# A change to a kernel

A Trainium2 kernel in Tile. Each change is traced through the code before it is run; then its result is given, and at the end why.

## The inputs

From the reference program:

~~~python
kernel_name = 'mk_recurrent_d1_jaxref_r4_19e06c'
def setup_inputs(seed: int=0):
    np.random.seed(seed)
    _w = jnp.asarray
    def _L0_attn_setup():
        import jax, jax.numpy as jnp
        import numpy as np
        EMBED_DIM = 256
        NUM_HEADS = 16
        CONTEXT = 250
        MAX_PERIOD = 10000.0
        HEAD_DIM = EMBED_DIM // NUM_HEADS
        def _apply_rope(q, k):
            B, H, T, D = q.shape
            ds = jnp.arange(D // 2, dtype=jnp.float32)
            freqs = jnp.exp(ds * (-np.log(MAX_PERIOD) * 2.0 / D))
            ts = jnp.arange(T, dtype=jnp.float32)
            ang = ts[:, None] * freqs[None, :]
            cos = jnp.cos(ang)
            sin = jnp.sin(ang)
            def rot(x):
                xr = x.reshape(B, H, T, D // 2, 2)
                xa, xb = (xr[..., 0], xr[..., 1])
                ya = xa * cos - xb * sin
                yb = xa * sin + xb * cos
                return jnp.stack([ya, yb], axis=-1).reshape(B, H, T, D)
            return (rot(q), rot(k))
        key = jax.random.key(seed)
        k1, k2, k3 = jax.random.split(key, 3)
        B, T = (2, 512)
        query = jax.random.normal(k1, (B, T, EMBED_DIM), jnp.float32)
        in_proj_w = jax.random.normal(k2, (3 * EMBED_DIM, EMBED_DIM), jnp.float32) * EMBED_DIM ** (-0.5)
        out_proj_w = jax.random.normal(k3, (EMBED_DIM, EMBED_DIM), jnp.float32) * EMBED_DIM ** (-0.5)
        return {'query': query, 'in_proj_w': in_proj_w, 'out_proj_w': out_proj_w}
    _L0_attn_in = _L0_attn_setup()
    def _L0_ffn_setup():
        import jax, jax.numpy as jnp
        import numpy as np
        import math
        D_IN = 256
        FEATURES = (1024, 1024, 256)
        BATCH, SEQ = (8, 512)
        def _conn_dense(kernel_bool, x):
            w = jnp.where(kernel_bool, jnp.float32(1.0), jnp.float32(-1.0))
            return x @ w
        key = jax.random.key(seed)
        kx, kk0, kk1, kk2 = jax.random.split(key, 4)
        x = jax.random.normal(kx, (BATCH, SEQ, D_IN), dtype=jnp.float32)
        k0 = jax.random.randint(kk0, (2 * D_IN, FEATURES[0]), 0, 2).astype(jnp.bool_)
        k1 = jax.random.randint(kk1, (FEATURES[0], FEATURES[1]), 0, 2).astype(jnp.bool_)
        k2 = jax.random.randint(kk2, (FEATURES[1], FEATURES[2]), 0, 2).astype(jnp.bool_)
        s0 = jnp.asarray(1.0 / math.sqrt(2 * D_IN), dtype=jnp.float32)
        s1 = jnp.asarray(1.0 / math.sqrt(FEATURES[0]), dtype=jnp.float32)
        s2 = jnp.asarray(1.0 / math.sqrt(FEATURES[1]), dtype=jnp.float32)
        return {'x': x, 'k0': k0, 'k1': k1, 'k2': k2, 's0': s0, 's1': s1, 's2': s2}
    _L0_ffn_in = _L0_ffn_setup()
    _d = {'L0_attn_query': _L0_attn_in['query'], 'L0_attn_in_proj_w': _L0_attn_in['in_proj_w'], 'L0_attn_out_proj_w': _L0_attn_in['out_proj_w'], 'L0_ffn_k0': _L0_ffn_in['k0'], 'L0_ffn_k1': _L0_ffn_in['k1'], 'L0_ffn_k2': _L0_ffn_in['k2'], 'L0_ffn_s0': _L0_ffn_in['s0'], 'L0_ffn_s1': _L0_ffn_in['s1'], 'L0_ffn_s2': _L0_ffn_in['s2']}
    _x0 = _d['L0_attn_query']
    _d['L0_attn_query'] = jax.random.normal(jax.random.fold_in(jax.random.key(seed), 1), (8, 512, 256), dtype=_x0.dtype)
    del _x0
    return _d
~~~

## The kernel

This version passes the check below.

~~~python
import heapq
import itertools
from contextlib import ExitStack
import concourse.bass as bass
import concourse.tile as tile
from concourse import mybir
from concourse.bass import ds, ts
from concourse.masks import make_identity
from concourse._compat import with_exitstack
F32 = mybir.dt.float32
F32R = mybir.dt.float32r
U8 = mybir.dt.uint8
AF = mybir.ActivationFunctionType
ALU = mybir.AluOpType
HEADS = 16
CONTEXT = 250
MAX_PERIOD = 10000.0
EPS = 1e-5
MASKED = -1e30
LEAST, MOST = 1e-20, 1e30
@with_exitstack
def tile_attention_times_gated_ffn(
    ctx: ExitStack,
    tc: tile.TileContext,
    x: bass.AP,
    w_qkv: bass.AP,
    w_o: bass.AP,
    k0: bass.AP,
    k1: bass.AP,
    k2: bass.AP,
    s: bass.AP,
    rope: bass.AP,
    out: bass.AP,
):
    nc = tc.nc
    P = 128
    B, T, E = x.shape
    H = HEADS
    D = E // H
    NT = T // P
    EC = E // P
    F0, F1 = k0.shape[1], k1.shape[1]
    NF0, NF1 = F0 // P, F1 // P
    SEEN = (CONTEXT + P) // 2 * 2
    WIN = 3 * P
    NG = H // 4
    assert CONTEXT <= 2 * P and D == 16 and EC == 2 and NT == 4 and NG == 4
    const = ctx.enter_context(tc.tile_pool(name="const", bufs=1))
    xpool = ctx.enter_context(tc.tile_pool(name="xpool", bufs=3))
    one = ctx.enter_context(tc.tile_pool(name="one", bufs=1))
    stacks = ctx.enter_context(tc.tile_pool(name="stacks", bufs=2))
    turned = ctx.enter_context(tc.tile_pool(name="turned", bufs=1))
    work = ctx.enter_context(tc.tile_pool(name="work", bufs=2))
    small = ctx.enter_context(tc.tile_pool(name="small", bufs=4))
    hpool = ctx.enter_context(tc.tile_pool(name="hpool", bufs=1))
    dram = ctx.enter_context(tc.tile_pool(name="dram", bufs=2, space=bass.MemoryType.DRAM))
    PSUM = bass.MemoryType.PSUM
    ps_s = ctx.enter_context(tc.tile_pool(name="ps_s", bufs=2, space=PSUM))
    ps_o = ctx.enter_context(tc.tile_pool(name="ps_o", bufs=1, space=PSUM))
    ps_m = ctx.enter_context(tc.tile_pool(name="ps_m", bufs=3, space=PSUM))
    xs = {}
    def load_x(b, t):
        xs[b, t] = xpool.tile([P, E], F32, tag=f"x{t}", name=f"x_{b}_{t}")
        nc.sync.dma_start(xs[b, t], x[b, ts(t, P), :])
    raw = ctx.enter_context(ExitStack())
    raw_pool = raw.enter_context(tc.tile_pool(name="raw", bufs=1))
    s_sb = const.tile([P, 3], F32, name="s_sb")
    wqkv_sb = const.tile([P, EC, 3 * E], F32, name="wqkv_sb")
    wo_sb = const.tile([P, EC, E], F32, name="wo_sb")
    rope_sb = const.tile([P, 2, T], F32, name="rope_sb")
    kb0 = raw_pool.tile([P, 2 * EC, F0], U8, name="kb0")
    kb1 = raw_pool.tile([P, NF0, F1], U8, name="kb1")
    kb2 = raw_pool.tile([P, NF1, E], U8, name="kb2")
    nc.scalar.dma_start(s_sb, s.partition_broadcast(P))
    nc.scalar.dma_start(kb0, k0.rearrange("(c p) f -> p c f", p=P))
    for t in range(NT):
        load_x(0, t)
    nc.scalar.dma_start(wqkv_sb, w_qkv.rearrange("(c p) f -> p c f", p=P))
    nc.sync.dma_start(rope_sb, rope.rearrange("i p t -> p i t"))
    nc.sync.dma_start(kb1, k1.rearrange("(c p) f -> p c f", p=P))
    nc.sync.dma_start(kb2, k2.rearrange("(c p) f -> p c f", p=P))
    nc.sync.dma_start(wo_sb, w_o.rearrange("(c p) f -> p c f", p=P))
    ident = const.tile([P, P], F32, name="ident")
    make_identity(nc, ident)
    ones = const.tile([P, 1], F32, name="ones")
    nc.gpsimd.memset(ones, 1.0)
    minus_half = const.tile([P, NT], F32, name="minus_half")
    nc.gpsimd.memset(minus_half, -0.5)
    v_pads = []
    for i in range(2):
        vp = const.tile([P, NT, H * (D + 1) + D], F32, name=f"v_pad{i}")
        nc.gpsimd.memset(vp, 1.0)
        v_pads.append(vp)
    counts = const.tile([P, B], F32, name="counts")
    w0_sb = const.tile([P, EC, F0], F32R, name="w0_sb")
    w1_sb = const.tile([P, NF0, F1], F32R, name="w1_sb")
    w2_sb = const.tile([P, NF1, E], F32R, name="w2_sb")
    sgn = const.tile([P, 3], F32, name="sgn")
    sgn2 = const.tile([P, 3], F32, name="sgn2")
    sgnn = const.tile([P, 3], F32, name="sgnn")
    scales = const.tile([P, 2], F32, name="scales")
    def signs():
        nc.vector.tensor_scalar(sgn2, s_sb, 0.0, None, ALU.is_gt)
        nc.vector.tensor_scalar(sgnn, s_sb, 0.0, None, ALU.is_lt)
        nc.vector.tensor_tensor(sgn, sgn2, sgnn, ALU.subtract)
        nc.vector.tensor_scalar(sgn2, sgn, 2.0, None, ALU.mult)
        nc.vector.tensor_scalar(sgnn, sgn, -1.0, None, ALU.mult)
    def make_w0(c):
        nc.vector.tensor_tensor(w0_sb[:, c], kb0[:, c], kb0[:, EC + c], ALU.subtract)
    def make_w1(c, engine):
        if engine is nc.scalar:
            nc.scalar.activation(
                w1_sb[:, c], kb1[:, c], AF.Identity, bias=sgnn[:, 1:2], scale=sgn2[:, 1:2]
            )
        else:
            engine.tensor_scalar(
                w1_sb[:, c], kb1[:, c], sgn2[:, 1:2], sgnn[:, 1:2], ALU.mult, ALU.add
            )
    def make_w2():
        nc.gpsimd.tensor_scalar(w2_sb, kb2, 2.0, -1.0, ALU.mult, ALU.add)
        mag = small.tile([P, 3], F32, tag="mag", name="mag")
        nc.vector.tensor_tensor(mag, s_sb, sgn, ALU.mult)
        nc.vector.tensor_scalar(
            mag[:, 0:1], mag[:, 0:1], 8.0, mag[:, 1:2], ALU.mult, ALU.mult
        )
        nc.vector.tensor_tensor(scales[:, 0:1], mag[:, 0:1], s_sb[:, 2:3], ALU.mult)
        nc.vector.tensor_scalar(scales[:, 1:2], scales[:, 0:1], -1.0, None, ALU.mult)
    SEQ = 42.0
    L1, L2, L3 = 0.87, 3.45, 1.87
    states = {}
    def run(pieces):
        clock, count_, due = 0.0, itertools.count(), []
        def follow(at, more):
            for delay, f in more if isinstance(more, list) else ():
                heapq.heappush(due, (at + delay, next(count_), f))
        for _, cost, f in sorted(pieces, key=lambda piece: piece[0]):
            while due and due[0][0] <= clock:
                at, _, g = heapq.heappop(due)
                follow(at, g())
            more = f()
            clock += cost
            follow(clock, more)
        while due:
            at, _, g = heapq.heappop(due)
            follow(at, g())
    def stats(b):
        st = states[b] = {"v": v_pads[b % 2]}
        mv = small.tile([P, NT, 2], F32, tag="mv", name=f"mv_{b}")
        rstd = small.tile([P, NT], F32, tag="rstd", name=f"rstd_{b}")
        for t in range(NT):
            bn = small.tile([P, 6], F32, tag="bn", name=f"bn_{b}_{t}")
            nc.vector.bn_stats(bn, xs[b, t])
            nc.vector.bn_aggr(mv[:, t, :], bn)
        nc.vector.tensor_scalar(rstd, mv[:, :, 1], EPS, None, ALU.add)
        nc.gpsimd.tensor_tensor(rstd, rstd, minus_half, ALU.pow)
        st["mv"], st["rstd"] = mv, rstd
    def norm(b, t):
        st = states[b]
        xn = st["xn", t] = work.tile([P, E], F32, tag="xn", name=f"xn_{b}_{t}")
        nc.vector.tensor_scalar(
            xn, xs[b, t], st["mv"][:, t, 0:1], st["rstd"][:, t : t + 1],
            ALU.subtract, ALU.mult,
        )
    def turn_x(b, t):
        st = states[b]
        xn = st.pop(("xn", t))
        if t == 0:
            st["xT"] = one.tile([P, EC, T], F32, tag="xT", name=f"xT_{b}")
            for p in "hl":
                st["x" + p] = one.tile([P, EC, T], F32R, tag="x" + p, name=f"x{p}_{b}")
        pt = ps_m.tile([P, EC, P], F32, tag="mm", name=f"xnT_ps_{b}_{t}")
        for c in range(EC):
            nc.tensor.transpose(pt[:, c, :], xn[:, ts(c, P)], ident)
        hi, lo = (st["x" + p][:, :, ts(t, P)] for p in "hl")
        def parts_():
            nc.scalar.mul(hi, pt, sgn[:, 0:1])
            nc.vector.tensor_copy(st["xT"][:, :, ts(t, P)], pt)
        def low():
            nc.vector.scalar_tensor_tensor(
                lo, pt, sgn[:, 0:1], hi.bitcast(F32), ALU.mult, ALU.subtract
            )
        return [(0.0, parts_), (0.5, low)]
    def project_v(b, t):
        st = states[b]
        v = ps_m.tile([P, H, D], F32, tag="mm", name=f"v_ps_{b}_{t}")
        for c in range(EC):
            nc.tensor.matmul(
                v.rearrange("p h d -> p (h d)"),
                st["xT"][:, c, ts(t, P)],
                wqkv_sb[:, c, 2 * E :],
                start=(c == 0),
                stop=(c == EC - 1),
            )
        vs = st["v"][:, t, : H * (D + 1)].rearrange("p (h d) -> p h d", d=D + 1)
        return [(0.0, lambda: nc.scalar.copy(vs[:, :, 0:D], v))]
    def project(b, what, part):
        st = states[b]
        col = E * "qk".index(what) + P * "ab".index(part)
        ps = ps_m.tile([P, T], F32, tag="mm", name=f"{what}{part}_ps_{b}")
        for c in range(EC):
            nc.tensor.matmul(
                ps, wqkv_sb[:, c, ds(col, P)], st["xT"][:, c, :],
                start=(c == 0), stop=(c == EC - 1),
            )
        m = turned.tile(
            [P, 2, T], F32, tag=f"m{part}", name=f"m_{what}{part}_{b}",
            bufs=2 if part == "a" else 1,
        )
        st[what, part] = m
        def times(i):
            nc.vector.tensor_tensor(
                m[:, i], ps, rope_sb[:, i if part == "a" else 1 - i], ALU.mult
            )
        def both():
            times(0)
            times(1)
            if part == "b":
                return [
                    (1.4, lambda: rotate(b, what)),
                    (4.0, lambda: split_hi(b, what)),
                    (5.1, lambda: split_lo(b, what)),
                ]
        return [(0.0, both)]
    def rotate(b, what):
        st = states[b]
        m, n = st[what, "a"], st.pop((what, "b"))
        for i, op in enumerate((ALU.subtract, ALU.add)):
            nc.gpsimd.tensor_tensor(m[:, i], m[:, i], n[:, i], op)
    def to_dram(b, what, part, tile_):
        st = states[b]
        for turn in range(2 if what == "q" else 1):
            if part == 0:
                st["dram", what, turn] = dram.tile(
                    [P, 4, T], F32, tag=f"{what}{turn}", name=f"d{what}{turn}_{b}"
                )
            nc.sync.dma_start(
                st["dram", what, turn][:, ds(2 * (part ^ turn), 2), :], tile_.bitcast(F32)
            )
    def split_hi(b, what):
        st = states[b]
        hi = st["hi"] = turned.tile([P, 2, T], F32R, tag="hi", name=f"{what}h_{b}")
        nc.scalar.copy(hi, st[what, "a"])
        to_dram(b, what, 0, hi)
    def split_lo(b, what):
        st = states[b]
        m = st.pop((what, "a"))
        lo = m.bitcast(F32R)
        nc.vector.tensor_tensor(lo, m, st["hi"].bitcast(F32), ALU.subtract)
        to_dram(b, what, 1, lo)
    def stack(b, g):
        st = states[b]
        for what in ("k0", "q0", "q1"):
            t = stacks.tile([P, T], F32R, tag=what, name=f"{what}_{b}_{g}")
            rows = st["dram", what[0], int(what[1])][32 * g : 32 * g + 32]
            nc.sync.dma_start(t.bitcast(F32), rows.rearrange("p n t -> (p n) t"))
            st[what, g] = t
    def prepare(b):
        if b == 0:
            at = dict(stats=-40, norm=-38, x=-36, k=0, q=3, v=9)
            dx, dp, dv = 1.0, 1.5, 1.5
        else:
            at = dict(stats=9, norm=13.5, x=15, k=21, q=24, v=28)
            dx, dp, dv = 1.3, 1.5, 1.6
            at = {n: SEQ * (b - 1) + f for n, f in at.items()}
        out = [(at["stats"], 0, lambda: stats(b))]
        for t in range(NT):
            out += [
                (at["norm"] + dx * t, 0, lambda t=t: norm(b, t)),
                (at["x"] + dx * t, 0.25, lambda t=t: turn_x(b, t)),
                (at["v"] + dv * t, 0.87, lambda t=t: project_v(b, t)),
            ]
        for what in "kq":
            out += [
                (at[what], 1.75, lambda w=what: project(b, w, "a")),
                (at[what] + dp, 1.75, lambda w=what: project(b, w, "b")),
            ]
        return out
    def layer(b, name, src, w, f, part=0, parts_=1):
        st = states[b]
        nc_in = w.shape[1]
        if f == 0:
            for p in "hl":
                st[name + p] = hpool.tile(
                    [P, NF0, T], F32R, tag=f"{name}{p}", name=f"{name}{p}_{b}"
                )
        if part == 0:
            st["h"] = ps_m.tile([P, T], F32, tag="mm", name=f"h_ps_{b}_{f}")
        ph = st["h"]
        for c in range(nc_in * part // parts_, nc_in * (part + 1) // parts_):
            for i, p in enumerate("hl"):
                nc.tensor.matmul(
                    ph, w[:, c, ts(f, P)], st[src + p][:, c, :],
                    start=(c == 0 and i == 0), stop=(c == nc_in - 1 and i == 1),
                )
        if part + 1 < parts_:
            return
        hi, lo = (st[name + p][:, f, :] for p in "hl")
        def low():
            nc.vector.scalar_tensor_tensor(
                lo, ph, 0.0, hi.bitcast(F32), ALU.max, ALU.subtract
            )
        return [(0.0, lambda: nc.scalar.activation(hi, ph, AF.Relu)), (0.6 if f + 1 < NF0 else 0.0, low)]
    def last(b, t, at_once):
        st = states[b]
        pz = ps_m.tile([P, E], F32, tag="mm", name=f"z_ps_{b}_{t}")
        for c in range(NF1):
            for i, p in enumerate("hl"):
                nc.tensor.matmul(
                    pz, st["h2" + p][:, c, ts(t, P)], w2_sb[:, c, :],
                    start=(c == 0 and i == 0), stop=(c == NF1 - 1 and i == 1),
                )
        gate = st["gate", t] = one.tile([P, E], F32, tag=f"gate{t}", name=f"gate_{b}_{t}")
        den = st["den", t] = one.tile([P, E], F32, tag=f"den{t}", name=f"den_{b}_{t}")
        def ends():
            nc.scalar.activation(den, pz, AF.Exp, scale=scales[:, 1:2])
            nc.vector.tensor_scalar(gate, pz, scales[:, 0:1], None, ALU.mult)
        def add():
            nc.gpsimd.tensor_scalar(den, den, 1.0, None, ALU.add)
            return [(0.9, lambda: gate_ready(b, t))] if at_once else None
        return [(0.0, ends), (0.5, add)]
    def gate_ready(b, t):
        st = states[b]
        gate, den = st["gate", t], st.pop(("den", t))
        nc.vector.reciprocal(den, den)
        return [(1.8, lambda: nc.gpsimd.tensor_tensor(gate, gate, den, ALU.mult))]
    def last_at(b, t):
        return SEQ * (b + 1) + (2 * L1 * (t + 1) + L3 * t if b + 1 < B else L3 * t)
    def finish_ffn(b, t, at_once):
        out = [(last_at(b, t), L3, lambda: last(b, t, at_once))]
        if not at_once:
            out.append((SEQ * (b + 1) + 14.5 + 2.4 * t, 0, lambda: gate_ready(b, t)))
        return out
    def ffn(b):
        now = SEQ * b + (NT * L3 if b == 0 else 0)
        out = []
        for f in range(NF0):
            out.append((now, L1, lambda f=f: layer(b, "h1", "x", w0_sb, f)))
            now += L1
            if f % 2 and b > 0:
                now += L3
        for f in range(NF1):
            for i in range(2):
                out.append(
                    (now, L2 / 2, lambda f=f, i=i: layer(b, "h2", "h1", w1_sb, f, i, 2))
                )
                now += L2 / 2
        return out
    seen = [min(SEEN, T - j * P) for j in range(NT)]
    parts = [[(0, 0)], [(1, 0)], [(2, 0), (3, seen[2])]]
    assert seen[2] + seen[3] == WIN and seen[2] == 2 * P
    steps = [(g, i) for g in range(NG) for i in range(len(parts))]
    pending = []
    def scores(b, g, i):
        st = states[b]
        n = sum(seen[j] for j, _ in parts[i])
        p = probs.tile([P, 4, WIN], F32, tag="p", name=f"p_{b}_{g}_{i}")
        sc = [
            ps_s.tile([P, 2, T], F32, tag="sc", name=f"sc_{b}_{g}_{i}_{half}")
            for half in range(2)
        ]
        for j, off in parts[i]:
            for turn in range(2):
                for r in range(4):
                    row = slice(32 * r, 32 * r + 32)
                    nc.tensor.matmul(
                        sc[r // 2][:, r % 2, ds(off, seen[j])],
                        st["k0", g][row, ts(j, P)],
                        st[f"q{turn}", g][row, ds(j * P, seen[j])],
                        start=(turn == 0),
                        stop=(turn == 1),
                        skip_group_check=True,
                    )
        def exps():
            for half in range(2):
                nc.scalar.activation(
                    p[:, 2 * half : 2 * half + 2, :n], sc[half][:, :, :n], AF.Exp,
                    scale=D ** -0.5,
                )
            return [(1.6, lambda: mask(i, p))]
        return p, exps
    def mask(i, p):
        for j, off in parts[i]:
            block = p[:, :, ds(off, P)]
            nc.gpsimd.affine_select(
                out=block, in_=block, compare_op=ALU.is_ge, fill=0.0,
                base=0, pattern=[[0, 4], [1, P]], channel_multiplier=-1,
            )
            if seen[j] > CONTEXT:
                block = p[:, :, ds(off + CONTEXT, seen[j] - CONTEXT)]
                nc.gpsimd.affine_select(
                    out=block, in_=block, compare_op=ALU.is_ge,
                    fill=0.0, base=-1, pattern=[[0, 4], [-1, seen[j] - CONTEXT]],
                    channel_multiplier=1,
                )
    def values(b, g, i, p):
        st = states[b]
        if i == 0:
            st["po"] = ps_o.tile([P, T], F32, tag="po", name=f"po_{b}_{g}")
        po = st["po"]
        for j, off in parts[i]:
            for r in range(4):
                nc.tensor.matmul(
                    po[32 * r : 32 * r + 32, ds(j * P, seen[j])],
                    st["v"][:, j, ds((4 * g + r) * (D + 1), 2 * D)],
                    p[:, r, ds(off, seen[j])],
                    start=(j == 0),
                    stop=(j == NT - 1),
                    skip_group_check=True,
                )
        if i + 1 == len(parts):
            keep(b, g, po)
    def keep(b, g, po):
        oT = outs.tile([P, T], F32, tag=f"oT{g}", name=f"oT_{b}_{g}")
        nc.scalar.copy(oT, po)
        states[b]["oT", g] = oT
    def flush():
        if pending:
            values(*pending.pop())
    def step(b, g, i):
        p, exps = scores(b, g, i)
        had = len(pending)
        flush()
        pending.append((b, g, i, p))
        return [(-0.7 if had else 0.0, exps)]
    def attention(b):
        first = SEQ * b + (17.5 if b == 0 else 0.0)
        end = SEQ * b + (29.0 if b + 1 == B else SEQ)
        d = (end - first) / len(steps)
        out = []
        for n, (g, i) in enumerate(steps):
            now = first + d * n
            out.append((now, 1.25, lambda g=g, i=i: step(b, g, i)))
            if i == 0:
                before = now - 3 * d + 0.1 if g or b else now - 2.0
                out.append((before, 0, lambda g=g: stack(b, g)))
        if b + 1 == B:
            out.append((end, 0.7, flush))
        return out, end
    def normalise(b, t):
        st = states[b]
        pn = ps_m.tile([P, H, 2 * D], F32, tag="mm", name=f"o_ps_{b}_{t}")
        for g in range(NG):
            nc.tensor.transpose(
                pn[:, 4 * g : 4 * g + 4, :].rearrange("p h d -> p (h d)"),
                st["oT", g][:, ts(t, P)],
                ident,
            )
        if t == 0:
            st["inverse"] = small.tile([P, NT, H], F32, tag="inverse", name=f"inverse_{b}")
        rs = st["inverse"][:, t, :].rearrange("p (h one) -> p h one", one=1)
        o = work.tile([P, H, D], F32, tag="xn", name=f"o_{b}_{t}")
        st["o", t] = o.rearrange("p h d -> p (h d)")
        def divide():
            nc.vector.reciprocal(rs, pn[:, :, D : D + 1])
            nc.vector.tensor_tensor(
                o, pn[:, :, 0:D], rs.to_broadcast([P, H, D]), ALU.mult
            )
        return [(0.0, divide)]
    def turn_o(b, t):
        st = states[b]
        o = st.pop(("o", t))
        pn = ps_m.tile([P, EC, P], F32, tag="mm", name=f"on_ps_{b}_{t}")
        for c in range(EC):
            nc.tensor.transpose(pn[:, c, :], o[:, ts(c, P)], ident)
        if t == 0:
            st["onT"] = one.tile([P, EC, T], F32, tag="onT", name=f"onT_{b}")
        return [
            (0.0, lambda: nc.vector.tensor_copy(st["onT"][:, :, ts(t, P)], pn))
        ]
    def project_o(b, t):
        st = states[b]
        pp = ps_m.tile([P, E], F32, tag="mm", name=f"att_ps_{b}_{t}")
        for c in range(EC):
            nc.tensor.matmul(
                pp, st["onT"][:, c, ts(t, P)], wo_sb[:, c, :],
                start=(c == 0), stop=(c == EC - 1),
            )
        def product():
            y = st["gate", t]
            nc.vector.tensor_tensor(y, pp, y, ALU.mult)
            return [(0.5, store)]
        def store():
            y = st.pop(("gate", t))
            nc.gpsimd.tensor_tensor(y, y, xs[b, t], ALU.add)
            nc.sync.dma_start(out[b, ts(t, P), :], y)
        return [(0.0 if b + 1 < B else 2.5, product)]
    def count(b):
        inverse = states[b]["inverse"].rearrange("p t h -> p (t h)")
        inside = small.tile([P, NT * H], F32, tag="inside", name=f"inside_{b}")
        nc.vector.tensor_scalar(inside, inverse, 1 / MOST, None, ALU.is_ge)
        nc.vector.scalar_tensor_tensor(
            inside, inverse, 1 / LEAST, inside, ALU.is_le, ALU.mult,
            accum_out=counts[:, b : b + 1],
        )
    def finish(b, first):
        out = []
        for t in range(NT):
            t0 = first + 1.5 * t
            t2 = SEQ * (b + 1) + 18.0 + 2.4 * t if b + 1 < B else last_at(b, t + 1) + 0.1
            out += [
                (t0, 0.45, lambda t=t: normalise(b, t)),
                (t0 + 1.4, 0.25, lambda t=t: turn_o(b, t)),
                (t2, 0.87, lambda t=t: project_o(b, t)),
            ]
        out.append((first + 1.5 * NT, 0, lambda: count(b)))
        return out
    probs = outs = None
    def swap():
        nonlocal probs, outs
        raw.close()
        probs = ctx.enter_context(tc.tile_pool(name="probs", bufs=2))
        outs = ctx.enter_context(tc.tile_pool(name="outs", bufs=1))
    everything = [(-41, 0, signs), (-12, 0, make_w2), (-5, 0, swap)]
    for c in range(EC):
        everything.append((-39 + 0.1 * c, 0, lambda c=c: make_w0(c)))
    for c in range(NF0):
        everything.append(
            (-20 + c, 0, lambda c=c: make_w1(c, nc.gpsimd if c % 2 else nc.scalar))
        )
    for b in range(B):
        everything += prepare(b) + ffn(b)
        for t in range(NT):
            everything += finish_ffn(b, t, b + 1 == B)
            if b + 1 < B:
                at = SEQ * (b - 1) + 30.0 if b else 2.0
                everything.append((at + t, 0, lambda b=b, t=t: load_x(b + 1, t)))
        pieces, end = attention(b)
        everything += pieces + finish(b, end + 1.2)
    ET = mybir.EngineType
    with tc.manual_schedule(engines={ET.PE, ET.DVE, ET.Activation, ET.Pool, ET.SP}):
        run(everything)
    total = ps_m.tile([1, B], F32, tag="mm", name="total")
    nc.tensor.matmul(total, ones, counts, start=True, stop=True)
    found_f = small.tile([1, 1], F32, tag="found", name="found_f")
    nc.vector.tensor_reduce(found_f, total, mybir.AxisListType.X, ALU.add)
    whole = small.tile([1, 1], mybir.dt.int32, tag="whole", name="whole")
    nc.vector.tensor_copy(whole, found_f)
    n_rows = P * B * NT * H
    found = nc.values_load(whole[0:1, 0:1], min_val=0, max_val=n_rows)
    def shifted(b, g, t, r, po):
        st = states[b]
        row = slice(32 * r, 32 * r + 32)
        j0 = max(0, t - 2)
        n = (t + 1 - j0) * P
        h = 4 * g + r
        sc = ps_s.tile([P, 2, T], F32, tag="sc", name=f"f_sc_{b}_{t}_{h}")
        for turn in range(2):
            nc.tensor.matmul(
                sc[:, 0, :n],
                st[f"q{turn}", g][row, ts(t, P)],
                st["k0", g][row, ds(j0 * P, n)],
                start=(turn == 0),
                stop=(turn == 1),
            )
        p = probs.tile([P, 4, WIN], F32, tag="p", name=f"f_p_{b}_{t}_{h}")
        x_, e, eT = p[:, 0, :n], p[:, 1, :n], p[:, 2, :]
        nc.scalar.copy(x_, sc[:, 0, :n])
        off = (t - j0) * P
        nc.gpsimd.affine_select(
            out=x_, in_=x_, compare_op=ALU.is_ge, fill=MASKED,
            base=off, pattern=[[-1, n]], channel_multiplier=1,
        )
        nc.gpsimd.affine_select(
            out=x_, in_=x_, compare_op=ALU.is_ge, fill=MASKED,
            base=CONTEXT - 1 - off, pattern=[[1, n]], channel_multiplier=-1,
        )
        top = small.tile([P, 1], F32, tag="top", name=f"f_top_{b}_{t}_{h}")
        nc.vector.tensor_reduce(top, x_, mybir.AxisListType.X, ALU.max)
        nc.vector.tensor_scalar(x_, x_, top, None, ALU.subtract)
        nc.scalar.activation(e, x_, AF.Exp, scale=D ** -0.5)
        pt = ps_s.tile([P, 2, T], F32, tag="sc", name=f"f_pt_{b}_{t}_{h}")
        for j in range(n // P):
            nc.tensor.transpose(pt[:, 0, ts(j, P)], e[:, ts(j, P)], ident)
        nc.scalar.copy(eT[:, :n], pt[:, 0, :n])
        for j in range(n // P):
            nc.tensor.matmul(
                po[32 * r : 32 * r + 32, ts(t, P)],
                st["v"][:, j0 + j, ds(h * (D + 1), 2 * D)],
                eT[:, ts(j, P)],
                start=(j == 0),
                stop=(j == n // P - 1),
            )
    with tc.If(found < n_rows):
        for b in range(B):
            for t in range(NT):
                load_x(b, t)
            run(prepare(b))
            run(ffn(b))
            for t in range(NT):
                run(finish_ffn(b, t, True))
            for g in range(NG):
                stack(b, g)
                po = ps_o.tile([P, T], F32, tag="po", name=f"f_po_{b}_{g}")
                for t in range(NT):
                    for r in range(4):
                        shifted(b, g, t, r, po)
                keep(b, g, po)
            run(finish(b, 0))
def _rope(t, d):
    import numpy as np
    i = np.arange(d // 2, dtype=np.float32)
    freqs = np.exp(i * np.float32(-np.log(MAX_PERIOD) * 2.0 / d)).astype(np.float32)
    ang = np.arange(t, dtype=np.float32)[:, None] * freqs[None, :]
    both = np.stack([np.cos(ang).T, np.sin(ang).T])
    return np.tile(both, (1, HEADS, 1)).astype(np.float32)
def kernel(**inputs):
    import numpy as np
    import concourse.bacc as bacc
    from concourse.bass_utils import run_bass_kernel_spmd
    given = {k: np.asarray(v) for k, v in inputs.items()}
    x = given["L0_attn_query"]
    B, T, E = x.shape
    D = E // HEADS
    pairs = np.arange(E).reshape(HEADS, D // 2, 2).transpose(2, 0, 1).reshape(-1)
    order = np.concatenate([pairs, E + pairs, 2 * E + np.arange(E)])
    laid_out = {
        "x": x,
        "w_qkv": given["L0_attn_in_proj_w"][order].T,
        "w_o": given["L0_attn_out_proj_w"].T,
        "k0": given["L0_ffn_k0"],
        "k1": given["L0_ffn_k1"],
        "k2": given["L0_ffn_k2"],
        "s": np.stack([given[f"L0_ffn_s{i}"].reshape(()) for i in range(3)]),
        "rope": _rope(T, D),
    }
    nc = bacc.Bacc(
        "TRN2", target_bir_lowering=False, num_devices=1, dynamic_dma_scratch_size=1024
    )
    arrays, args = {}, []
    for name, a in laid_out.items():
        a = np.ascontiguousarray(a)
        arrays[f"in_{name}_dram"] = a
        args.append(
            nc.dram_tensor(
                f"in_{name}_dram", a.shape, mybir.dt.from_np(a.dtype), kind="ExternalInput"
            ).ap()
        )
    args.append(nc.dram_tensor("out_dram", (B, T, E), F32, kind="ExternalOutput").ap())
    with tile.TileContext(nc) as tc:
        tile_attention_times_gated_ffn(tc, *args)
    r = run_bass_kernel_spmd(nc, [arrays], core_ids=[0])
    return r.results[0]["out_dram"]
~~~

## The check

Each version is built for the chip and then run in the instruction-level simulator with its race detector on. The run must end, and the outputs must be finite and agree with the reference within bounds. A version can fail by a data race, a semaphore race, a deadlock, NaN or inf, wrong values, a read of memory that it has not written, or a refusal by the build. The simulator fills memory that was never written with NaN and refuses most reads of bytes that still belong to an earlier tile. Tile gives a tile its slot at its first write; tiles of one tag take their slots in the order in which the code first writes them, while other ready work may be reordered; a deadlock over slots is found when the kernel is built. The race detector takes semaphore waits and drains, with what follows from them, as order. Queue order serves between TensorE's matmuls and transposes, except in the row-tile case below; on another engine it does not order a compute instruction's write after an earlier compute instruction's read, whatever the distance. It also counts as data races, when nothing orders them, two engines on one PSUM bank and 32-partition quadrant, reads included; two matmuls from different row tiles of one tiling mode into one bank and quadrant; and two Pool instructions in which different Q7 cores both read or both write the same 16 partitions, the cores being counted from each operand's start partition. A wait on an engine's compute instruction covers its earlier compute instructions. Most reads of SBUF or PSUM bytes last written under another tensor's name are refused, padding included.

## Change 1, to the kernel above

~~~diff
--- before.py
+++ after.py
@@ -325,10 +325,12 @@
         return [(1.8, lambda: nc.gpsimd.tensor_tensor(gate, gate, den, ALU.mult))]
     def last_at(b, t):
         return SEQ * (b + 1) + (2 * L1 * (t + 1) + L3 * t if b + 1 < B else L3 * t)
+    def late(b, t):
+        return SEQ * (b + 1) + (31.0 + 3.5 * t if b + 2 < B else 18.0 + 2.5 * t)
     def finish_ffn(b, t, at_once):
         out = [(last_at(b, t), L3, lambda: last(b, t, at_once))]
         if not at_once:
-            out.append((SEQ * (b + 1) + 14.5 + 2.4 * t, 0, lambda: gate_ready(b, t)))
+            out.append((late(b, t) - 3.5, 0, lambda: gate_ready(b, t)))
         return out
     def ffn(b):
         now = SEQ * b + (NT * L3 if b == 0 else 0)
@@ -422,20 +424,26 @@
         flush()
         pending.append((b, g, i, p))
         return [(-0.7 if had else 0.0, exps)]
-    def attention(b):
-        first = SEQ * b + (17.5 if b == 0 else 0.0)
-        end = SEQ * b + (29.0 if b + 1 == B else SEQ)
-        d = (end - first) / len(steps)
+    def attention(b, among):
+        first, end = SEQ * b + (17.5 if b == 0 else 0.0), ends_at(b)
+        inside = sorted((at, cost) for at, cost, _ in among if first <= at < end)
+        whole = sum(cost for _, cost in inside)
+        times, done = [], 0.0
+        for at, cost in inside:
+            if len(times) < len(steps) and done * len(steps) >= whole * len(times):
+                times.append(at - 0.01)
+            done += cost
         out = []
         for n, (g, i) in enumerate(steps):
-            now = first + d * n
-            out.append((now, 1.25, lambda g=g, i=i: step(b, g, i)))
+            out.append((times[n], 1.25, lambda g=g, i=i: step(b, g, i)))
             if i == 0:
-                before = now - 3 * d + 0.1 if g or b else now - 2.0
+                before = times[n - 3] + 0.01 if g else first - (10.0 if b else 2.0)
                 out.append((before, 0, lambda g=g: stack(b, g)))
         if b + 1 == B:
             out.append((end, 0.7, flush))
-        return out, end
+        return out
+    def ends_at(b):
+        return SEQ * b + (29.0 if b + 1 == B else SEQ)
     def normalise(b, t):
         st = states[b]
         pn = ps_m.tile([P, H, 2 * D], F32, tag="mm", name=f"o_ps_{b}_{t}")
@@ -496,7 +504,7 @@
         out = []
         for t in range(NT):
             t0 = first + 1.5 * t
-            t2 = SEQ * (b + 1) + 18.0 + 2.4 * t if b + 1 < B else last_at(b, t + 1) + 0.1
+            t2 = late(b, t) if b + 1 < B else last_at(b, t + 1) + 0.1
             out += [
                 (t0, 0.45, lambda t=t: normalise(b, t)),
                 (t0 + 1.4, 0.25, lambda t=t: turn_o(b, t)),
@@ -522,10 +530,11 @@
         for t in range(NT):
             everything += finish_ffn(b, t, b + 1 == B)
             if b + 1 < B:
-                at = SEQ * (b - 1) + 30.0 if b else 2.0
+                at = SEQ * b + 1.5 if b else 2.0
                 everything.append((at + t, 0, lambda b=b, t=t: load_x(b + 1, t)))
-        pieces, end = attention(b)
-        everything += pieces + finish(b, end + 1.2)
+        everything += finish(b, ends_at(b) + 1.2)
+    for b in range(B):
+        everything += attention(b, everything)
     ET = mybir.EngineType
     with tc.manual_schedule(engines={ET.PE, ET.DVE, ET.Activation, ET.Pool, ET.SP}):
         run(everything)
~~~

### Trace

**Step 1. Hunks.**
- Hunk 1 adds `late(b, t)` and moves `gate_ready` to `late - 3.5` (tags `gate{t}`, `den{t}`, one slot each).
- Hunk 2 makes `attention` place its twelve steps by summed piece cost in `among`. It touches the `stacks` tags (2 slots), `sc`, `p`, `po` and `oT{g}`, and adds `ends_at`.
- Hunk 3 moves `project_o` to `late` (`onT`, `mm`, `gate{t}`, `xs`).
- Hunk 4 moves `load_x(b+1)` for b ≥ 1 to `SEQ * b + 1.5` (tag `x{t}`, 3 slots) and builds attention last, over `everything`.

**Step 2. Names and list building.** `whole` and `inside` are assigned in `attention`, so they are local there. `ends_at` and `late` are bound before any call. In `everything += attention(b, everything)` the call finishes before the extension. Pieces of block b-1 stay below `end`, so they do not enter block b's window. Space and shapes do not change.

**Step 3. Does `times` always reach 12?** At most one time is added per piece.
- Middle window (b = 1..6): h1 6.96 + h2 27.6 + last 7.48 + normalise 1.8 + turn_o 1 + project_o 3.48 + turn_x 1 + project 7 + v 3.48 = 59.8, so the spacing is 4.98.
- b = 0 from 17.5: about 35.13, spacing 2.93.
- b = 7 up to 29: 6.96 + 7.48 + 1.8 + 1 + 3.48 + 9·1.725 = 36.245, spacing 3.02.

The largest cost is 1.87, below every spacing, and the last piece (0.87 or 1.725) begins beyond 11/12. Twelve times exist in each window, so `times[n]` cannot run off the end.

**Step 4. Is the mask issued before `values` reads p?** After a step ending at clock c, exps are due at c - 0.7 and the mask at c + 0.9 (c + 1.6 for the first step). Consecutive steps have at least spacing minus one piece between them: 2.93 - 1.75 = 1.18, and 3.02 - 1.87 = 1.15. In block 0 the first gap is at least 2.93. At the end, step 11 of b = 7 sits at 28.23, and the 1.725 piece at 28.24 precedes the flush at 29. Step 11 of b = 0 sits at 40.305, with 1.725 before the next step at 41.99. `while due and due[0][0] <= clock` therefore emits every mask in time.

**Step 5. Stacks.** `stack(b, 0)` is at relative 32 of the previous window. It must follow `to_dram`: `split_lo` is due 5.1 after project q,b at 25.5. The pieces from 26.5 to 31.7 add more than 9, so the DRAM tile is written first. It reuses the slot of (b-1, 2), last read at step 8. In a middle window 8/12 is 39.87, reached after the piece at 28 (39.91), so step 8 is at 28.23. In block 0 it is at 31.68. Both precede 32. `stack(g)` follows step 3g-3, after the last reader of g-2. Closed by `times[n - 3] + 0.01`.

**Step 6. x slots.** Load 3 reuses x0's slot. `project_o(0, 3)` is at 73 + 10.5 = 83.5 and its store comes within 0.5 of clock after the product. The load for t = 3 is at 84 + 4.5 = 88.5, and several pieces lie between. Load 7 at 253.5 onward reuses x4, stored from 241 to 251.5. `stats(b + 1)` at relative 9 follows the loads, the last at 4.5. So neither the SP wait nor the first read is inverted.

**Step 7. Gate, den, onT.** `gate_ready` at 27.5 + 3.5t follows `add` (last at 12.57). Its multiply is due 1.8 later, and the 3.5 keys up to `project_o` cost over 3. For b = 6, 14.5 to 18 contains 2·1.725 = 3.45, still enough. Up to b = 5, the next block's `last` writes gate and den at 42 + 1.74 + 3.61t, after stores near 31 + 3.5t. `onT` is read until 41.5 and written next at 44.6; for b = 6 its reads end at 25.5 and the next write is at 31.6.

**Step 8. mm slots around a half-finished h tile.** Holds for f = 4, 5, 6, 7 run 28.24–29.965, 31.69–33.415, 35.14–36.865 and 38.59–40.315. Inside them lie v at 29.6 and 32.8 only; `project_o` at 31, 34.5, 38 and 41.5 falls between tiles. In block 7 the f = 1, 2 and 3 holds, 17.89–19.615, 21.34–23.065 and 24.79–26.515, hold one `project_o` each. Three slots suffice.

**Step 9. `oT{g}`, one slot.** Does `keep(b+1, 0)` come before `normalise(b, 3)` at relative 5.7? In a middle window step 3 needs 14.95, reached at 12.56: later, so fine. For b = 7 it needs 36.245/4 = 9.061. Costs before 5.6 are 0.87·4 + 0.45·3 + 0.25·2 + 1.87·2 = 9.07. Step 3 is therefore at 5.59, and `nc.scalar.copy(oT, po)` for oT_7_0 is issued before `normalise(6, 3)` transposes oT_6_0.

ScalarE waits there for TensorE. The question is whether TensorE needs anything later on ScalarE before those transposes:
- `scores(7, 1, 0)` needs the sc slots, freed by exps of step 2, issued before the piece at 4.48.
- `values(7, 0, 2)` needs its mask on Pool, issued before step 3.
- `turn_o(6, 2)` needs o and the mm slot of normalise(6, 2), both from VectorE.
- `normalise(6, 3)` needs the mm slot of f3, freed by a Relu already queued and its `low`.
- The mm tile of last(6, 1) has its Exp queued before step 3 too.

No edge returns to the copy or to what follows it. Step 4, whose values needs po, comes after the piece at 8.09, past 5.7. The wait resolves. This relies on the manual order holding per engine; how `manual_schedule` works inside is not printed.

**Step 10. oT read after write.** `normalise(b, 0)` at relative 1.2 needs `keep(b, 3)`, run by the flush in step 0 of b + 1 at -0.01. For b = 7 the flush at 29 precedes 30.2. Both are in order.

**Step 11. Fallback branch.** `run(finish(b, 0))` sorts `late` keys after its normalise and turn_o keys, and gates are ready through `at_once`. Its order is as needed.

**Step 12. Weighing.** No new operand or engine appears, and the data dependences stay in program order. The riskiest access is the early oT_7_0 write of step 9. It is closed by the Relu and Exp being queued before that copy, so TensorE reaches `st["oT", g][:, ts(t, P)]` without it. If something fails, a slot deadlock at the build is likeliest. The forecast is a pass.

Verdict before the run: it passes the check (chance of passing: 72 in 100).

### Result

The version passed the check.

## Why change 1 passed

A near version deadlocked:

~~~text
DeadlockException: Deadlock detected!
Tile onT_7_6483 (needed by I-6484, InstTensorCopy from kernel.py::474) is waiting for a slot of tag 'onT' of pool 'one' (bufs=1); all of that tag's slots are held by onT_6_5945.
If the tiles on a line above must be live at the same time, raise bufs= for their tag or give some of them another tag.
  line 646, in kernel: with tile.TileContext(nc) as tc:
~~~

From that version to this one:

~~~diff
--- before.py
+++ after.py
@@ -326,8 +326,10 @@
     def last_at(b, t):
         return SEQ * (b + 1) + (2 * L1 * (t + 1) + L3 * t if b + 1 < B else L3 * t)
+    def late(b, t):
+        return SEQ * (b + 1) + (31.0 + 3.5 * t if b + 2 < B else 18.0 + 2.5 * t)
     def finish_ffn(b, t, at_once):
         out = [(last_at(b, t), L3, lambda: last(b, t, at_once))]
         if not at_once:
-            out.append((SEQ * (b + 1) + 27.5 + 3.5 * t, 0, lambda: gate_ready(b, t)))
+            out.append((late(b, t) - 3.5, 0, lambda: gate_ready(b, t)))
         return out
     def ffn(b):
@@ -503,5 +505,5 @@
         for t in range(NT):
             t0 = first + 1.5 * t
-            t2 = SEQ * (b + 1) + 31.0 + 3.5 * t if b + 1 < B else last_at(b, t + 1) + 0.1
+            t2 = late(b, t) if b + 1 < B else last_at(b, t + 1) + 0.1
             out += [
                 (t0, 0.45, lambda t=t: normalise(b, t)),
~~~

In the near version tag `onT` (pool `one`, one slot) fails at the last block. `turn_o(7, 0)` is keyed `t0 + 1.4`. With `ends_at(7)` = 323, `t0` = 324.2, so the key is 325.6. Its `tensor_copy` is the first write of `onT_7` and needs every reader of `onT_6` done. Those readers are the matmuls of `project_o(6, t)`.

In the near version `t2` for b = 6 was 294 + 31 + 3.5t: 325, 328.5, 332 and 335.5. Three of the four readers were placed after the copy that needs the slot. The copy stood on VectorE. The `product` multiplies and the `divide` pieces that follow it use the same engine, so the `mm` tiles likely could not be freed for TensorE to reach those readers. The message names `onT_7` waiting for `onT_6`; the rest of the cycle is inferred.

The change closes it with `18.0 + 2.5 * t` in `late` when `b + 2 < B` is false. The keys become 312, 314.5, 317 and 319.5, all before 325.6. Earlier blocks keep 31 to 41.5 against a next write at 44.6. The shared `late(b, t) - 3.5` moves `gate_ready` along.

The first kernel was safe by `18.0 + 2.4 * t`. The deciding rule is the message's: a one-slot tag whose holder must be released first.

On a chip. No chip run of this version is shown, and a pass in the simulator leaves that open.

The trace in hindsight. The forecast was right. Step 7 decided it: "for b = 6 its reads end at 25.5 and the next write is at 31.6" is the comparison the near version broke. Step 12 nevertheless named `oT_7_0` as the riskiest, and the message shows `onT` failing.

Step 2 is false in "Pieces of block b-1 stay below `end`, so they do not enter block b's window": `last`, `normalise`, `turn_o` and `project_o` of b-1 lie in that window, and step 3 itself counts them. The attention steps of b-1 do stay out.

Step 9's order rested on the unprinted `manual_schedule`; the pass settles that its early `oT_7_0` copy does not deadlock at the build.

To carry over. When a fixed issue order moves the readers of a one-slot tile later, compare their last key with the first write of the next tile of that tag in every block, the shortened final block separately.
